# A change to a kernel

A Trainium2 kernel in raw Bass for eight cores. Each change is traced through the code before it is run; then its result is given, and at the end why.

## The inputs

From the reference program:

~~~python
kernel_name = 'mk_recurrent_d1_jaxref_1024_9f5075'
def setup_inputs(seed: int = 0):
    np.random.seed(seed)
    _w = jnp.asarray
    def _L0_attn_setup():
        import jax, jax.numpy as jnp
        import numpy as np
        DECAY_MIN = 0.9
        DECAY_MAX = 0.999
        def _reference_tuple_inner(x, Wq, Wk, Wv, Wo, bo, Wg, bg, decay_param):
            B, L, D = x.shape
            M = Wq.shape[1]
            decay = DECAY_MIN + jax.nn.sigmoid(decay_param) * (DECAY_MAX - DECAY_MIN)
            q = x @ Wq
            k = x @ Wk
            v = x @ Wv
            gates = jax.nn.sigmoid(x @ Wg + bg)[..., 0]
            S0 = jnp.zeros((B, M, M), x.dtype)
            def scan_fn(S, inp):
                q_t, k_t, v_t, g_t = inp
                gk = k_t * g_t[:, None]
                gv = v_t * g_t[:, None]
                S = decay * S + gk[:, :, None] * gv[:, None, :]
                out_t = jnp.einsum('bd,bde->be', q_t, S)
                return (S, out_t)
            S_final, outs = jax.lax.scan(scan_fn, S0, (q.transpose(1, 0, 2), k.transpose(1, 0, 2), v.transpose(1, 0, 2), gates.T))
            outs = outs.transpose(1, 0, 2)
            y = outs @ Wo + bo
            return (y, S_final)
        key = jax.random.key(seed)
        ks = jax.random.split(key, 6)
        B, L, D, M = (8, 4096, 1024, 64)
        s = 0.02
        return {'x': jax.random.normal(ks[0], (B, L, D), jnp.float32), 'Wq': jax.random.normal(ks[1], (D, M), jnp.float32) * s, 'Wk': jax.random.normal(ks[2], (D, M), jnp.float32) * s, 'Wv': jax.random.normal(ks[3], (D, M), jnp.float32) * s, 'Wo': jax.random.normal(ks[4], (M, D), jnp.float32) * s, 'bo': jnp.zeros((D,), jnp.float32), 'Wg': jax.random.normal(ks[5], (D, 1), jnp.float32) * s, 'bg': jnp.zeros((1,), jnp.float32), 'decay_param': jnp.full((1,), 0.5, jnp.float32)}
    _L0_attn_in = _L0_attn_setup()
    def _L0_ffn_setup():
        import jax, jax.numpy as jnp
        import numpy as np
        DIM = 1024
        HIDDEN = 3072
        SCALE = 1.0 / 127.0
        def _dequant(w_int, dtype):
            return w_int.astype(dtype) * jnp.asarray(SCALE, dtype)
        key = jax.random.key(seed)
        k_x, k_g, k_u, k_d = jax.random.split(key, 4)
        x = jax.random.normal(k_x, (4, 2048, DIM), dtype=jnp.float32)
        w_gate = jax.random.randint(k_g, (HIDDEN, DIM), -127, 128, dtype=jnp.int32)
        w_up = jax.random.randint(k_u, (HIDDEN, DIM), -127, 128, dtype=jnp.int32)
        w_down = jax.random.randint(k_d, (DIM, HIDDEN), -127, 128, dtype=jnp.int32)
        return {'x': x, 'w_gate': w_gate, 'w_up': w_up, 'w_down': w_down}
    _L0_ffn_in = _L0_ffn_setup()
    _d = {
        "L0_attn_x": _L0_attn_in["x"],
        "L0_attn_Wq": _L0_attn_in["Wq"],
        "L0_attn_Wk": _L0_attn_in["Wk"],
        "L0_attn_Wv": _L0_attn_in["Wv"],
        "L0_attn_Wo": _L0_attn_in["Wo"],
        "L0_attn_bo": _L0_attn_in["bo"],
        "L0_attn_Wg": _L0_attn_in["Wg"],
        "L0_attn_bg": _L0_attn_in["bg"],
        "L0_attn_decay_param": _L0_attn_in["decay_param"],
        "L0_ffn_w_gate": _L0_ffn_in["w_gate"],
        "L0_ffn_w_up": _L0_ffn_in["w_up"],
        "L0_ffn_w_down": _L0_ffn_in["w_down"],
    }
    _x0 = _d["L0_attn_x"]
    _d["L0_attn_x"] = jax.random.normal(jax.random.fold_in(jax.random.key(seed), 1), (4, 4096, 1024), dtype=_x0.dtype)
    del _x0
    return _d
~~~

## The kernel

This version passes the check below. Parts that the changes do not touch are left out, as marked.

~~~python
import numpy as np
import ml_dtypes
from contextlib import ExitStack
import concourse.bass as bass
import concourse.mybir as mybir
from concourse.bass_utils import run_bass_kernel_spmd
F32 = mybir.dt.float32
F16 = mybir.dt.float16
BF16 = mybir.dt.bfloat16
I32 = mybir.dt.int32
AF = mybir.ActivationFunctionType
OP = mybir.AluOpType
D = 1024
M = 64
H = 3072
N = 2048
NH = N // 2
NCH = N // 128
HCH = NCH // 2
NDC = D // 128
NHC = H // 128
WC = 194
NXS = 4
NGU = 5
NPAIR = NHC // 2
NCST = 64 + 192 + 4 + NCH + 2
QS = float(np.float32(1.0 / 127.0))
EPS = 1e-5
DECAY_MIN, DECAY_MAX = 0.9, 0.999
SIDE = ("tr", "cw", "kvg", "qkT", "px", "S0", "score", "recur")
PLAIN = [(0, 0), (1, 0), (0, 1), (1, 1)]
def stage_order():
    order = [("x_load", i) for i in range(NXS)]
    order += [("decay_0", 0), ("stats", 0), ("stats", 1), ("norm", 0), ("gu_load", 0),
              ("stats", 2), ("norm", 1), ("tr", 0), ("wa_load", 0),
              ("stats", 3), ("norm", 2), ("gu_load", 1), ("tr", 1), ("norm", 3),
              ("tr", 2), ("tr", 3), ("decay_1", 0)]
    order += [("x_load", i) for i in range(4, 8)]
    order += [("plain", 0), ("stats", 4), ("gu_load", 2), ("norm", 4), ("h", 0),
              ("stats", 5), ("gu_load", 3), ("norm", 5), ("stats", 6)]
    order += [("plain", 1), ("tr", 4), ("kvg", 0), ("norm", 6), ("h", 1), ("stats", 7),
              ("tr", 5), ("kvg", 1), ("norm", 7), ("tr", 6), ("kvg", 2),
              ("gu_load", 4), ("tr", 7), ("kvg", 3)]
    order += [("plain", 2), ("TS_0", 1), ("h", 2), ("kvg", 4), ("px_load", 0)]
    order += [("plain", 3), ("h", 3), ("TS_1", 1), ("kvg", 5), ("decay_2", 0)]
    slots = [[] for _ in range(4 * NPAIR)]
    slots[4] = [("kvg", 6), ("px_load", 1), ("cw", 0)]
    slots[5] = [("kvg", 7)]
    slots[7] = [("gates_0", 0)]
    slots[9] = [("gates_1", 0)]
    slots[12] = [("kvs_v", 0)]
    slots[16] = [("kvs_k", 0)]
    for i in range(16):
        slots[5 + 2 * i].append(("px_sq", i))
        slots[7 + 2 * i].append(("px", i))
        if i % 2 == 1 and i // 2 + 2 < 8:
            slots[7 + 2 * i].append(("px_load", i // 2 + 2))
    for c in range(HCH):
        slots[10 + 2 * c].append(("qkT", c))
    slots[38] += [("px_gates_0", 0)]
    slots[40] += [("px_gates_1", 0)]
    slots[41] += [("px_gates_2", 0)]
    slots[43] += [("S0", 0)]
    slots[44] += [("res_load", 0), ("res_load", 1)]
    for k in range(5):
        slots[43 + k] += [("score", k), ("mask", k)]
        if k > 0:
            slots[43 + k].append(("recur", k - 1))
    for pos in range(4, 4 * NPAIR):
        order.append(("win", pos))
        order += [("wd_load", n) for n in range(NHC) if 6 + n * 3 // 2 == pos]
        order += slots[pos]
    order += [("x_load", 8 + i) for i in range(NXS)]
    between = [[("recur", 4)], [("norm", 8), ("stats", 9), ("recur", 5), ("tr", 8)],
               [("norm", 10), ("x_load", 14), ("stats", 11), ("recur", 6), ("tr", 10)],
               [("norm", 12), ("stats", 13), ("recur", 7), ("tr", 12)],
               [("norm", 14), ("stats", 15), ("tr", 14), ("kvg", 9)],
               [("kvg", 11), ("kvg", 12), ("TS_0", 12)], [("kvg", 14), ("TS_1", 12)], [("qkT", 8)]]
    behind = [[("score", 5), ("mask", 5), ("stats", 8)],
              [("norm", 9), ("x_load", 12), ("x_load", 13), ("stats", 10), ("score", 6), ("mask", 6), ("tr", 9)],
              [("norm", 11), ("x_load", 15), ("stats", 12), ("score", 7), ("mask", 7), ("tr", 11)],
              [("norm", 13), ("stats", 14), ("tr", 13), ("kvg", 8)],
              [("norm", 15), ("tr", 15), ("kvg", 10)], [("kvg", 13)], [("kvg", 15)], [("qkT", 9)]]
    for i in range(HCH):
        if i >= 2:
            order.append(("res_load", i))
        order.append(("down_0", i))
        if i > 0:
            order.append(("final_1", i - 1))
        order += between[i] + [("down_1", i), ("final_0", i)] + behind[i]
    order.append(("final_1", HCH - 1))
    slots = [[] for _ in range(4 * NPAIR)]
    for c in range(2, HCH):
        slots[c].append(("qkT", 8 + c))
    slots[2].append(("gates_0", 1))
    slots[4].append(("gates_1", 1))
    slots[6].append(("kvs_v", 1))
    slots[7].append(("kvs_k", 1))
    for k in range(HCH):
        slots[12 + 3 * k] += [("score", 8 + k), ("mask", 8 + k)]
        slots[14 + 3 * k] += [("recur", 8 + k)]
    for pos in range(4 * NPAIR):
        order += [("win", 4 * NPAIR + pos)] + slots[pos]
    for i in range(HCH):
        order += [("res_load", 8 + i), ("down_0", 8 + i)]
        if i > 0:
            order.append(("final_1", 7 + i))
        order += [("down_1", 8 + i), ("final_0", 8 + i)]
    order.append(("final_1", 15))
    return order
def build_nc():
    nc = bass.Bass("TRN2", target_bir_lowering=False)
    xpfm = nc.dram_tensor("xpfm", [8, 128, NDC * 256], F32, kind="ExternalInput").ap()
    xtm = nc.dram_tensor("xtm", [N, D], F32, kind="ExternalInput").ap()
    wall = nc.dram_tensor("wall", [128, NDC * WC], F32, kind="ExternalInput").ap()
    wob = nc.dram_tensor("wob", [M + 1, D], F32, kind="ExternalInput").ap()
    wgu = nc.dram_tensor("wgu", [NHC, 128, 2048], I32, kind="ExternalInput").ap()
    wdt = nc.dram_tensor("wdt", [NHC, 128, 1024], I32, kind="ExternalInput").ap()
    cst = nc.dram_tensor("cst", [128, NCST], F32, kind="ExternalInput").ap()
    out = nc.dram_tensor("out", [N, D], F32, kind="ExternalOutput").ap()
    order = stage_order()
    with ExitStack() as stack:
        E_ = stack.enter_context
        sb = lambda name, shape, dt: E_(nc.sbuf_tensor(name, shape, dt))
        xnT = sb("xnT", [128, NDC * NH], F16)
        wd = sb("wd", [128, NHC * 1024], BF16)
        hT = sb("hT", [128, NHC * NH], BF16)
        gu = [sb(f"gu{i}", [128, 2048], F16) for i in range(NGU)]
        xs = [sb(f"xs{i}", [128, D], F32) for i in range(NXS)]
        xnt = [sb(f"xnt{i}", [128, D], F16) for i in range(2)]
        xpsq = [sb(f"xpsq{i}", [128, NDC * 128], BF16) for i in range(2)]
        S_w = [sb(f"S_w{i}", [128, 1024], F16) for i in range(4)]
        m5 = [sb(f"m5_{i}", [128, 512], F32) for i in range(2)]
        wa = sb("wa", [128, NDC * WC], BF16)
# ... lines 135 to 174 left out
        bank = [E_(nc.psum_tensor(f"bank{i}", [128, 512], F32)) for i in range(8)]
        W_A, W_B, W_D = bank[4:6], bank[0:2], bank[2:4]
        sem = lambda name: E_(nc.semaphore(name))
        ld_const = sem("ld_const")
        ld_wa = sem("ld_wa")
        ld_wo = sem("ld_wo")
        ld_x = [sem(f"ld_x{i}") for i in range(NXS)]
        ld_xp = [sem(f"ld_xp{i}") for i in range(2)]
        ld_gate = [sem(f"ld_gate{i}") for i in range(NGU)]
        ld_up = [sem(f"ld_up{i}") for i in range(NGU)]
        ld_wd = sem("ld_wd")
        ld_res = [sem(f"ld_res{i}") for i in range(2)]
# ... lines 187 to 200 left out
        pe_m4 = sem("pe_m4")
        pe_m5 = sem("pe_m5")
        pe_m6 = sem("pe_m6")
        pe_m7 = sem("pe_m7")
        pe_down = sem("pe_down")
        pe_wo = sem("pe_wo")
        act_norm = sem("act_norm")
        act_xnT = sem("act_xnT")
        act_qkT = sem("act_qkT")
# ... lines 210 to 234 left out
        dve_T = sem("dve_T")
        dve_S = sem("dve_S")
        dve_add = sem("dve_add")
        dve_h = sem("dve_h")
# ... lines 239 to 246 left out
        def xnT_by_act(i):
            return i % 4 == 0
        def xnT_done(i):
            if xnT_by_act(i):
                return act_xnT, sum(xnT_by_act(j) for j in range(i + 1))
            return dve_xnT, sum(not xnT_by_act(j) for j in range(i + 1))
        def read_out(stage, i):
            if stage == "tr":
                return xnT_done(i)
            sem_of = {"cw": dve_cw, "kvg": dve_kvg, "qkT": act_qkT, "px": dve_px, "S0": dve_S0,
                      "score": dve_mask, "recur": dve_state}
            return sem_of[stage], i + 1
        side_bank, side_free, at = {}, {}, [None, None]
        for n, unit in enumerate(u for u in order if u[0] in SIDE and not (u[0] == "tr" and u[1] < 4)):
            side_bank[unit] = bank[6 + n % 2]
            if at[n % 2]:
                side_free[unit] = read_out(*at[n % 2])
            at[n % 2] = unit
        for i in range(4):
            side_bank["tr", i] = bank[2 + i]
        def gu_loads(idx):
            return 16 * (idx // NGU + 1)
        def hcols(hc, n0, n):
            return slice(hc * NH + n0, hc * NH + n0 + n)
        block = stack.enter_context(nc.Block())
        @block.tensor
        def _(pe):
            def plain(k):
                hc, nh = PLAIN[k]
                buf = gu[hc % NGU]
                gate, up = bank[2 * (k % 3)], bank[2 * (k % 3) + 1]
                if nh == 0:
                    pe.wait_ge(ld_gate[hc % NGU], gu_loads(hc))
                if hc == 0:
                    pe.wait_ge(*xnT_done(nh * 4))
# ... lines 282 to 290 left out
                if nh == 0:
                    pe.wait_ge(ld_up[hc % NGU], gu_loads(hc))
                for dc in range(NDC):
                    mm = pe.matmul(out=up[:], lhsT=buf[:, 1024 + dc * 128:1024 + (dc + 1) * 128],
                                   rhs=xnT[:, dc * NH + nh * 512:dc * NH + nh * 512 + 512],
                                   start=(dc == 0), stop=(dc == NDC - 1))
                mm.then_inc(pe_up, 1)
            def product(out, weight, moving, start):
                for d in range(4):
                    mm = pe.matmul(out=out[:], lhsT=weight(d), rhs=moving(d), start=(start and d == 0),
                                   stop=(d == 3), skip_group_check=True)
                return mm
            def win(k):
                g, q = k // 4, k % 4
                w, half, first = g - 1, g // NPAIR, g in (1, NPAIR)
                buf = [gu[(2 * g + i) % NGU] for i in range(2)]
                A = lambda m, r, c: lambda d: buf[r - 1][:, m * 1024 + (4 * c - 4 + d) * 128:
                                                         m * 1024 + (4 * c - 3 + d) * 128]
                B = lambda r, c: lambda d: xnT[:, (4 * r - 4 + d) * NH + (c - 1) * 512:
                                               (4 * r - 4 + d) * NH + c * 512]
                S = lambda i, m: lambda d: S_w[i - 1][:, m * 512 + d * 128:m * 512 + (d + 1) * 128]
                T = lambda i: lambda d: T_w[i - 1][:, d * 512:(d + 1) * 512]
                if q == 0:
                    if first:
                        pe.wait_ge(ld_gate[2 * g % NGU], gu_loads(2 * g))
                        pe.wait_ge(ld_up[2 * g % NGU], gu_loads(2 * g))
                    if g == NPAIR:
                        pe.wait_ge(dve_sg, 15)
                    else:
                        pe.wait_ge(act_silu, 4 * g)
                    product(W_A[0], A(0, 1, 1), B(1, 1), True).then_inc(pe_m1, 1)
                    if first:
                        pe.wait_ge(dve_S, 4 * w + 1)
                    product(W_D[0], S(1, 0), T(1), True).then_inc(pe_m5, 1)
                    if g == NPAIR:
                        pe.wait_ge(dve_sg, 16)
                    else:
                        pe.wait_ge(dve_h, 4 * g)
                    product(W_A[1], A(1, 1, 1), B(1, 1), True).then_inc(pe_m1, 1)
                    product(W_D[1], S(1, 1), T(1), True).then_inc(pe_m5, 1)
                elif q == 1:
                    if first:
                        pe.wait_ge(dve_S, 4 * w + 2)
                    pe.wait_ge(act_seed, 4 * w + 1)
                    product(W_A[0], S(2, 0), T(2), False).then_inc(pe_m6, 1)
                    product(W_B[0], A(0, 1, 2), B(2, 1), False).then_inc(pe_m2, 1)
                    pe.wait_ge(act_seed, 4 * w + 3)
                    product(W_A[1], S(2, 1), T(2), False).then_inc(pe_m6, 1)
                    product(W_B[1], A(1, 1, 2), B(2, 1), False).then_inc(pe_m2, 1)
                elif q == 2:
                    if first:
                        pe.wait_ge(dve_S, 4 * w + 4)
                    pe.wait_ge(dve_add, 4 * w + 1)
                    product(W_A[0], S(3, 0), T(3), False).then_inc(pe_m7, 1)
                    product(W_D[0], S(4, 0), B(2, 2), False).then_inc(pe_m3, 1)
                    pe.wait_ge(dve_add, 4 * w + 2)
                    product(W_A[1], S(3, 1), T(3), False).then_inc(pe_m7, 1)
                else:
                    if first:
                        pe.wait_ge(dve_T, 4 * half + 4)
                    pe.wait_ge(dve_add, 4 * w + 3)
                    product(W_A[0], A(0, 2, 2), T(4), False).then_inc(pe_m4, 1)
                    product(W_D[1], S(4, 1), B(2, 2), False).then_inc(pe_m3, 1)
                    pe.wait_ge(dve_add, 4 * w + 4)
                    product(W_A[1], A(1, 2, 2), T(4), False).then_inc(pe_m4, 1)
            def down(i, dh):
                for hc in range(NHC):
                    if i % 8 == 0 and dh == 0 and hc == NHC - 2:
                        pe.wait_ge(dve_h, (i // 8 + 1) * 4 * NPAIR)
                    mm = pe.matmul(out=bank[2 * (i % 2) + dh][:],
                                   lhsT=hT[:, hcols(hc, (i % 8) * 128, 128)],
                                   rhs=wd[:, hc * 1024 + dh * 512:hc * 1024 + dh * 512 + 512],
                                   start=(hc == 0), stop=(hc == NHC - 1))
                mm.then_inc(pe_down, 1)
            def down_0(i):
                if i == 0:
                    pe.wait_ge(ld_wd, 16 * NHC)
                if i % 8 >= 2:
                    pe.wait_ge(act_final, 2 * (i - 2) + 2)
                down(i, 0)
            def down_1(i):
                if i == 0:
                    pe.wait_ge(ld_wo, 16)
                if i % 8 >= 1:
                    pe.wait_ge(dve_sg, 2 * i)
                pe.wait_ge(dve_state, i + 1)
                for dh in range(2):
                    mm = pe.matmul(out=bank[4 + dh][:], lhsT=outsa[:, (i % 8) * 128:(i % 8 + 1) * 128],
                                   rhs=wo[:, dh * 512:(dh + 1) * 512], start=True, stop=True)
                mm.then_inc(pe_wo, 1)
                down(i, 1)
            pe.wait_ge(ld_const, 16)
            for stage, i in order:
                ps = side_bank.get((stage, i))
                if (stage, i) in side_free:
                    pe.wait_ge(*side_free[stage, i])
                if stage == "tr":
                    pe.wait_ge(act_norm, i + 1)
                    for dc in range(NDC):
                        mm = pe.transpose(out=ps.bitcast(F16)[:, dc * 128:(dc + 1) * 128],
                                          in_=xnt[i % 2][:, dc * 128:(dc + 1) * 128],
                                          identity=id16)
                    mm.then_inc(pe_tr, 1)
                elif stage == "cw":
                    pe.wait_ge(ld_wa, 16)
                    for dc in range(NDC):
                        mm = pe.matmul(out=ps[:, 0:129], lhsT=mean_w,
                                       rhs=wa[:, dc * WC:dc * WC + 129],
                                       start=(dc == 0), stop=(dc == NDC - 1))
                    mm.then_inc(pe_cw, 1)
                elif stage == "kvg":
                    pe.wait_ge(*xnT_done(i))
                    for dc in range(NDC):
                        c0 = dc * NH + (i % 8) * 128
                        mm = pe.matmul(out=ps[:, 0:WC], lhsT=xnT[:, c0:c0 + 128],
                                       rhs=wa[:, dc * WC:(dc + 1) * WC],
                                       start=(dc == 0), stop=(dc == NDC - 1))
                    mm.then_inc(pe_kvg, 1)
                elif stage == "qkT":
                    c = i % 8
                    pe.wait_ge(dve_kvg, i + 1)
                    pe.transpose(out=ps.bitcast(BF16)[0:M, 0:128], in_=qtk[:, c * 64:(c + 1) * 64],
                                 identity=idb)
                    pe.transpose(out=ps.bitcast(BF16)[0:M, 128:256],
                                 in_=kv[:, c * 128:c * 128 + 64],
                                 identity=idb).then_inc(pe_qkT, 1)
                elif stage == "px":
                    t, c0 = i // 2, i % 2 * 1024
                    if i % 2 == 0:
                        pe.wait_ge(ld_xp[t % 2], 16 * (t // 2 + 1))
                    for dc in range(NDC):
                        pe.matmul(out=ps[:, 0:130], lhsT=xp[t % 2][:, c0 + dc * 128:c0 + (dc + 1) * 128],
# ... lines 423 to 443 left out
                elif stage == "recur":
# ... lines 445 to 448 left out
                    if i == 0:
                        pe.wait_ge(dve_S0, 1)
                    else:
                        pe.wait_ge(dve_state, i)
                    v_c = kvs[:, c * 128 + 64:(c + 1) * 128]
# ... lines 454 to 456 left out
                    pe.matmul(out=ps[0:M, 128:192], lhsT=kvs[:, c * 128:c * 128 + 64], rhs=v_c,
                              start=True, stop=True).then_inc(pe_recur, 1)
                elif stage == "plain":
                    plain(i)
                elif stage == "win":
                    win(i)
                elif stage == "down_0":
                    down_0(i)
                elif stage == "down_1":
                    down_1(i)
        @block.vector
        def _(v):
            def B_blk(r, c):
                return bass.AP(xnT, (4 * r - 4) * NH + (c - 1) * 512, [[NDC * NH, 128], [NH, 4], [1, 512]])
            def A_blk(g, r, c):
                return bass.AP(gu[(2 * g + r - 1) % NGU], (4 * c - 4) * 128,
                               [[2048, 128], [1024, 2], [1, 512]])
            def wait_weights(g, r):
                idx = 2 * g + r - 1
                v.wait_ge(ld_gate[idx % NGU], gu_loads(idx))
                v.wait_ge(ld_up[idx % NGU], gu_loads(idx))
            def S1(g):
                wait_weights(g, 2)
                v.tensor_tensor(out=S_w[0][:], in0=A_blk(g, 2, 1), in1=A_blk(g, 2, 2),
                                op=OP.add).then_inc(dve_S, 1)
            def S2(g):
                wait_weights(g, 1)
                v.wait_ge(dve_S, 4 * (g - 1) + 1)
                v.tensor_tensor(out=S_w[1][:], in0=S_w[0][:], in1=A_blk(g, 1, 1),
                                op=OP.subtract).then_inc(dve_S, 1)
            def S3(g):
                v.tensor_tensor(out=S_w[2][:], in0=A_blk(g, 1, 1), in1=A_blk(g, 2, 1),
                                op=OP.subtract).then_inc(dve_S, 1)
            def S4(g):
                v.wait_ge(dve_S, 4 * (g - 1) + 2)
                v.tensor_tensor(out=S_w[3][:], in0=A_blk(g, 1, 2), in1=S_w[1][:],
                                op=OP.subtract).then_inc(dve_S, 1)
            def h_of(g, r, c, up, silu):
                v.scalar_tensor_tensor(out=hT[:, hcols((2 * g + r - 1) % NHC, (c - 1) * 512, 512)],
                                       in0=up, scalar=QS, in1=silu, op0=OP.mult,
                                       op1=OP.mult).then_inc(dve_h, 1)
            v.memset(econst[:], float(np.exp(-1.0)))
            v.memset(outsa[M:M + 1, :], 1.0)
            v.memset(mhalf[:], -0.5).then_inc(dve_const, 1)
            for stage, i in order:
                ps = side_bank.get((stage, i))
                if stage == "stats":
                    v.wait_ge(ld_x[i % NXS], 16 * (i // NXS + 1))
                    v.bn_stats(out=bst[i % 2][:, 0:6], in_=xs[i % NXS][:, 0:512])
                    v.bn_stats(out=bst[i % 2][:, 6:12],
                               in_=xs[i % NXS][:, 512:1024]).then_inc(dve_bst, 1)
                    v.wait_ge(dve_bst, i + 1)
                    v.bn_aggr(out=mv[:, 2 * i:2 * i + 2], in_=bst[i % 2][:]).then_inc(dve_mv, 1)
                    v.wait_ge(dve_mv, i + 1)
                    v.tensor_scalar(out=ve[:, i:i + 1], in0=mv[:, 2 * i + 1:2 * i + 2], scalar1=EPS,
                                    scalar2=None, op0=OP.add).then_inc(dve_ve, 1)
                elif stage == "norm":
                    v.wait_ge(pool_rs, i + 1)
                    v.scalar_tensor_tensor(out=nb[:, i:i + 1], in0=mv[:, 2 * i:2 * i + 1], scalar=-1.0,
                                           in1=rs[:, i:i + 1], op0=OP.mult,
                                           op1=OP.mult).then_inc(dve_nb, 1)
                elif stage == "tr" and not xnT_by_act(i):
                    v.wait_ge(pe_tr, i + 1)
                    v.tensor_copy(out=bass.AP(xnT, (i % 8) * 128, [[NDC * NH, 128], [NH, NDC], [1, 128]]),
                                  in_=ps.bitcast(F16)[:]).then_inc(dve_xnT, 1)
                elif stage == "decay_1":
                    v.wait_ge(pool_dec, 1)
                    v.tensor_scalar(out=dtmp[1][:], in0=dtmp[0][:], scalar1=1.0, scalar2=None,
# ... lines 525 to 531 left out
                elif stage == "cw":
                    v.wait_ge(pe_cw, 1)
                    v.tensor_copy(out=cwn[:], in_=ps[:, 0:129]).then_inc(dve_cw, 1)
                elif stage == "kvg":
                    c = i % 8
                    if i == 0:
# ... lines 538 to 561 left out
                elif stage in ("kvs_v", "kvs_k"):
                    half_of = lambda t, c0: bass.AP(t, c0, [[HCH * 128, 128], [128, HCH], [1, 64]])
                    per_token = lambda t: bass.AP(t, 8 * i, [[NCH, 128], [1, HCH], [0, 64]])
                    if stage == "kvs_v":
                        v.wait_ge(dve_gate, 3 * i + 3)
                        v.tensor_tensor(out=half_of(kvs, 64), in0=half_of(kv, 64), in1=per_token(g8),
                                        op=OP.mult)
                    else:
                        v.tensor_tensor(out=half_of(kvs, 0), in0=half_of(kv, 0), in1=per_token(gw8),
                                        op=OP.mult).then_inc(dve_kvs, 1)
# ... lines 572 to 598 left out
                elif stage == "px_gates_1":
# ... lines 600 to 603 left out
                    v.tensor_scalar(out=t16[0][:], in0=t16[3][:], scalar1=bgb, scalar2=None,
                                    op0=OP.add).then_inc(dve_pzn, 1)
                elif stage == "px_gates_2":
                    v.wait_ge(pool_pe, 1)
                    v.wait_ge(pool_pw, 2)
# ... lines 609 to 651 left out
                elif stage == "TS_0":
# ... lines 653 to 657 left out
                    v.tensor_tensor(out=T_w[0], in0=B_blk(1, 2), in1=B_blk(1, 1),
                                    op=OP.subtract).then_inc(dve_T, 1)
                    S1(i)
                    v.wait_ge(dve_T, 4 * half + 1)
                    v.tensor_tensor(out=T_w[1], in0=B_blk(2, 2), in1=T_w[0],
                                    op=OP.subtract).then_inc(dve_T, 1)
                    S2(i)
                elif stage == "TS_1":
                    half = i // NPAIR
                    v.tensor_tensor(out=T_w[2], in0=B_blk(2, 2), in1=B_blk(1, 2),
                                    op=OP.subtract).then_inc(dve_T, 1)
                    S3(i)
                    S4(i)
                    v.wait_ge(dve_T, 4 * half + 2)
                    v.tensor_tensor(out=T_w[3], in0=B_blk(2, 1), in1=T_w[1],
                                    op=OP.subtract).then_inc(dve_T, 1)
                elif stage == "win":
                    g, q = i // 4, i % 4
                    w = g - 1
                    following = g % NPAIR != NPAIR - 1
                    if q == 1:
                        if following:
                            v.wait_ge(pe_m5, 2 * w + 2)
                            S1(g + 1)
                        for m in range(2):
                            v.wait_ge(act_seed, 4 * w + 2 * m + 2)
                            v.wait_ge(pe_m6, 2 * w + m + 1)
                            v.tensor_tensor(out=W_D[m][:], in0=W_A[m][:], in1=m5[m][:],
                                            op=OP.add).then_inc(dve_add, 1)
                        if following:
                            S2(g + 1)
                        v.wait_ge(act_silu, 4 * g + 1)
                        v.wait_ge(pe_m2, 2 * w + 2)
                        h_of(g, 1, 1, W_B[1][:], sg[0])
                    elif q == 2:
                        for m in range(2):
                            v.wait_ge(pe_m7, 2 * w + m + 1)
                            v.tensor_tensor(out=m5[m][:], in0=W_A[m][:], in1=m5[m][:],
                                            op=OP.add).then_inc(dve_add, 1)
                        if following:
                            S3(g + 1)
                    elif q == 3:
                        v.wait_ge(act_silu, 4 * g + 2)
                        v.wait_ge(dve_add, 4 * w + 4)
                        h_of(g, 2, 2, m5[1][:], sg[1])
                        v.wait_ge(act_silu, 4 * g + 3)
                        v.wait_ge(pe_m3, 2 * w + 2)
                        h_of(g, 1, 2, W_D[1][:], sg[2])
                        v.wait_ge(act_silu, 4 * g + 4)
                        v.wait_ge(pe_m4, 2 * w + 2)
                        h_of(g, 2, 1, W_A[1][:], sg[0])
                        if following:
                            S4(g + 1)
                elif stage in ("final_0", "final_1"):
                    dh = int(stage == "final_1")
                    cols = slice(dh * 512, (dh + 1) * 512)
                    v.wait_ge(act_final, 2 * i + dh + 1)
                    if dh == 0:
                        v.wait_ge(pe_wo, i + 1)
                        v.wait_ge(ld_res[i % 2], 16 * (i // 2 + 1))
                    v.tensor_tensor(out=gf[:, cols], in0=gf[:, cols], in1=bank[4 + dh][:],
                                    op=OP.mult).then_inc(dve_sg, 1)
                    v.wait_ge(dve_sg, 2 * i + dh + 1)
                    v.tensor_tensor(out=xr[i % 2][:, cols], in0=gf[:, cols],
                                    in1=xr[i % 2][:, cols], op=OP.add).then_inc(dve_res, 1)
        @block.scalar
        def _(s):
            s.dma_start(out=con[:], in_=cst).then_inc(ld_const, 16)
            s.wait_ge(dve_const, 1)
            s.activation(out=tscr[:], in_=mhalf[:], func=AF.Silu)
            for stage, i in order:
                ps = side_bank.get((stage, i))
                if stage == "norm":
                    s.wait_ge(dve_nb, i + 1)
                    if i >= 2:
                        s.wait_ge(pe_tr, i - 1)
                    s.activation(out=xnt[i % 2][:], in_=xs[i % NXS][:], func=AF.Identity,
                                 scale=rs[:, i:i + 1], bias=nb[:, i:i + 1]).then_inc(act_norm, 1)
                elif stage == "tr" and xnT_by_act(i):
                    s.wait_ge(pe_tr, i + 1)
                    s.activation(out=bass.AP(xnT, (i % 8) * 128, [[NDC * NH, 128], [NH, NDC], [1, 128]]),
# ... lines 739 to 744 left out
                elif stage == "px_sq":
# ... lines 746 to 750 left out
                    s.activation(out=xpsq[i % 2][:], in_=xp[t % 2][:, i % 2 * 1024:i % 2 * 1024 + 1024],
                                 func=AF.Square).then_inc(act_pxsq, 1)
                elif stage == "plain":
                    s.wait_ge(pe_gate, i + 1)
                    if i >= 2:
# ... lines 756 to 758 left out
                elif stage == "win":
                    g, q = i // 4, i % 4
                    w = g - 1
                    if q == 0:
                        for m in range(2):
                            s.wait_ge(pe_m1, 2 * w + m + 1)
                            s.activation(out=W_B[m][:], in_=W_A[m][:],
                                         func=AF.Copy).then_inc(act_seed, 1)
                            s.wait_ge(pe_m5, 2 * w + m + 1)
                            s.activation(out=m5[m][:], in_=W_D[m][:],
                                         func=AF.Copy).then_inc(act_seed, 1)
# ... lines 770 to 773 left out
                    elif q == 2:
# ... lines 775 to 778 left out
                        s.activation(out=sg[2], in_=W_D[0][:], func=AF.Silu,
                                     scale=QS).then_inc(act_silu, 1)
                    else:
                        s.wait_ge(pe_m4, 2 * w + 1)
                        s.activation(out=sg[0], in_=W_A[0][:], func=AF.Silu,
                                     scale=QS).then_inc(act_silu, 1)
                elif stage in ("final_0", "final_1"):
                    dh = int(stage == "final_1")
                    s.wait_ge(pe_down, 2 * i + dh + 1)
                    if i >= 1:
                        s.wait_ge(dve_res, 2 * i + dh - 1)
                    s.activation(out=gf[:, dh * 512:(dh + 1) * 512],
                                 in_=bank[2 * (i % 2) + dh][:], func=AF.Silu,
                                 scale=QS).then_inc(act_final, 1)
        @block.gpsimd
        def _(g):
            def load_gu(idx):
                buf, hc = gu[idx % NGU], idx % NHC
                g.dma_start(out=buf[:, 0:1024],
                            in_=wgu[hc][:, 0:1024]).then_inc(ld_gate[idx % NGU], 16)
                g.dma_start(out=buf[:, 1024:2048],
                            in_=wgu[hc][:, 1024:2048]).then_inc(ld_up[idx % NGU], 16)
            for stage, i in order:
                if stage == "gu_load":
                    load_gu(i)
                elif stage == "wa_load":
                    g.dma_start(out=wa[:], in_=wall).then_inc(ld_wa, 16)
                elif stage == "decay_0":
                    g.wait_ge(ld_const, 16)
                    g.wait_ge(dve_const, 1)
                    g.tensor_tensor(out=dtmp[0][:], in0=econst[:], in1=decb,
                                    op=OP.pow).then_inc(pool_dec, 1)
                elif stage == "decay_1":
                    g.wait_ge(dve_dcy, 3)
                    g.tensor_tensor(out=pw[:, 0:4], in0=bass.AP(dcy, 0, [[1, 128], [0, 4]]),
                                    in1=pexp[:, 0:4], op=OP.pow).then_inc(pool_pw, 1)
                elif stage == "decay_2":
                    g.tensor_tensor(out=pw[:, 4:4 + NCH], in0=bass.AP(dcy, 0, [[1, 128], [0, NCH]]),
                                    in1=pexp[:, 4:4 + NCH], op=OP.pow).then_inc(pool_pw, 1)
                elif stage == "stats":
                    g.wait_ge(dve_ve, i + 1)
                    g.tensor_tensor(out=rs[:, i:i + 1], in0=ve[:, i:i + 1], in1=mhalf[:],
                                    op=OP.pow).then_inc(pool_rs, 1)
                elif stage == "gates_0":
                    g.wait_ge(dve_zn, i + 1)
# ... lines 824 to 839 left out
                elif stage == "wd_load":
                    if i == 0:
                        g.dma_start(out=wo[:], in_=wob).then_inc(ld_wo, 16)
                    g.dma_start(out=wd[:, i * 1024:(i + 1) * 1024], in_=wdt[i]).then_inc(ld_wd, 16)
                elif stage == "plain" and i >= 2:
                    g.wait_ge(pe_up, i + 1)
                    load_gu(i + 3)
                elif stage == "win":
                    pair, w = i // 4, i // 4 - 1
                    if i % 4 == 1 and 2 * pair + 5 < 2 * NHC:
                        g.wait_ge(pe_m2, 2 * w + 2)
                        g.wait_ge(dve_S, 4 * w + 4)
                        load_gu(2 * pair + 5)
                    elif i % 4 == 3 and 2 * pair + 6 < 2 * NHC:
                        g.wait_ge(pe_m4, 2 * w + 2)
                        load_gu(2 * pair + 6)
        @block.sync
        def _(y):
            for stage, i in order:
                if stage == "x_load":
                    if 8 <= i < 12:
                        y.wait_ge((pe_m5, pe_m6, pe_m7, pe_m4)[i - 8], 2 * (NPAIR - 1))
                    elif i >= NXS:
                        y.wait_ge(act_norm, 4 if i < 8 else i - NXS + 1)
                    y.dma_start(out=xs[i % NXS][:],
                                in_=xtm[i * 128:(i + 1) * 128, :]).then_inc(ld_x[i % NXS], 16)
                elif stage == "res_load":
                    if i == 0:
                        y.wait_ge(pe_px, NCH)
                        y.wait_ge(act_pxsq, NCH)
                    if i >= 2:
                        y.wait_ge(st_out[i % 2], 32 * (i // 2))
                    y.dma_start(out=xr[i % 2][:],
                                in_=xtm[i * 128:(i + 1) * 128, :]).then_inc(ld_res[i % 2], 16)
                elif stage in ("final_0", "final_1"):
                    dh = int(stage == "final_1")
                    cols = slice(dh * 512, (dh + 1) * 512)
                    y.wait_ge(dve_res, 2 * i + dh + 1)
                    y.dma_start(out=out[i * 128:(i + 1) * 128, cols],
                                in_=xr[i % 2][:, cols]).then_inc(st_out[i % 2], 16)
            y.wait_ge(st_out[0], 32 * 8)
            y.wait_ge(st_out[1], 32 * 8)
    return nc
_CACHE = {}
def _get_nc():
    if "nc" not in _CACHE:
        nc = build_nc()
        nc.finalize()
        _CACHE["nc"] = nc
    return _CACHE["nc"]
def make_in_maps(L0_attn_x, L0_attn_Wq, L0_attn_Wk, L0_attn_Wv, L0_attn_Wo,
# ... lines 891 to 933 left out
    for core in range(8):
        b, hf = core // 2, core % 2
        xs = np.ascontiguousarray(x[b, hf * N:(hf + 1) * N, :])
        if hf == 1:
            xp = np.ascontiguousarray(
                x[b, 0:N, :].T.reshape(NDC, 128, 8, 2, 128).transpose(2, 1, 3, 0, 4)
                .reshape(8, 128, NDC * 256))
        else:
            xp = np.zeros((8, 128, NDC * 256), f32)
        in_maps.append({
# ... lines 944 to 957 left out
    for core in range(8):
# ... lines 959 to 962 left out
~~~

## The check

Each version is built for the chip and then run in the instruction-level simulator with its race detector on. The run must end, and the outputs must be finite and agree with the reference within bounds. A version can fail by a data race, a semaphore race, a deadlock, NaN or inf, wrong values, a read of memory that it has not written, or a refusal by the build. The simulator fills memory that was never written with NaN and refuses most reads of bytes that still belong to an earlier tile.

## Change 1, to the kernel above

~~~diff
--- before.py
+++ after.py
@@ -31,16 +31,15 @@
 PLAIN = [(0, 0), (1, 0), (0, 1), (1, 1)]
 def stage_order():
     order = [("x_load", i) for i in range(NXS)]
-    order += [("decay_0", 0), ("stats", 0), ("stats", 1), ("norm", 0), ("gu_load", 0),
-              ("stats", 2), ("norm", 1), ("tr", 0), ("wa_load", 0),
-              ("stats", 3), ("norm", 2), ("gu_load", 1), ("tr", 1), ("norm", 3),
-              ("tr", 2), ("tr", 3), ("decay_1", 0)]
-    order += [("x_load", i) for i in range(4, 8)]
-    order += [("plain", 0), ("stats", 4), ("gu_load", 2), ("norm", 4), ("h", 0),
+    order += [("decay_0", 0), ("gu_load", 0), ("stats", 0), ("wa_load", 0), ("stats", 1), ("norm", 0),
+              ("x_load", 4), ("gu_load", 1), ("stats", 2), ("norm", 1), ("x_load", 5), ("tr", 0),
+              ("stats", 3), ("norm", 2), ("x_load", 6), ("tr", 1), ("norm", 3), ("x_load", 7),
+              ("decay_1", 0), ("tr", 2), ("tr", 3), ("gu_load", 2)]
+    order += [("kvg", 0), ("plain", 0), ("stats", 4), ("norm", 4), ("h", 0),
               ("stats", 5), ("gu_load", 3), ("norm", 5), ("stats", 6)]
-    order += [("plain", 1), ("tr", 4), ("kvg", 0), ("norm", 6), ("h", 1), ("stats", 7),
-              ("tr", 5), ("kvg", 1), ("norm", 7), ("tr", 6), ("kvg", 2),
-              ("gu_load", 4), ("tr", 7), ("kvg", 3)]
+    order += [("plain", 1), ("tr", 4), ("kvg", 1), ("norm", 6), ("h", 1), ("stats", 7),
+              ("tr", 5), ("kvg", 2), ("norm", 7), ("tr", 6), ("kvg", 3),
+              ("gu_load", 4), ("tr", 7)]
     order += [("plain", 2), ("TS_0", 1), ("h", 2), ("kvg", 4), ("px_load", 0)]
     order += [("plain", 3), ("h", 3), ("TS_1", 1), ("kvg", 5), ("decay_2", 0)]
     slots = [[] for _ in range(4 * NPAIR)]
@@ -59,7 +58,7 @@
         slots[10 + 2 * c].append(("qkT", c))
     slots[38] += [("px_gates_0", 0)]
     slots[40] += [("px_gates_1", 0)]
-    slots[41] += [("px_gates_2", 0)]
+    slots[42] += [("px_gates_2", 0)]
     slots[43] += [("S0", 0)]
     slots[44] += [("res_load", 0), ("res_load", 1)]
     for k in range(5):
@@ -319,8 +318,7 @@
                     else:
                         pe.wait_ge(act_silu, 4 * g)
                     product(W_A[0], A(0, 1, 1), B(1, 1), True).then_inc(pe_m1, 1)
-                    if first:
-                        pe.wait_ge(dve_S, 4 * w + 1)
+                    pe.wait_ge(dve_S, 4 * w + 1)
                     product(W_D[0], S(1, 0), T(1), True).then_inc(pe_m5, 1)
                     if g == NPAIR:
                         pe.wait_ge(dve_sg, 16)
@@ -329,8 +327,7 @@
                     product(W_A[1], A(1, 1, 1), B(1, 1), True).then_inc(pe_m1, 1)
                     product(W_D[1], S(1, 1), T(1), True).then_inc(pe_m5, 1)
                 elif q == 1:
-                    if first:
-                        pe.wait_ge(dve_S, 4 * w + 2)
+                    pe.wait_ge(dve_S, 4 * w + 2)
                     pe.wait_ge(act_seed, 4 * w + 1)
                     product(W_A[0], S(2, 0), T(2), False).then_inc(pe_m6, 1)
                     product(W_B[0], A(0, 1, 2), B(2, 1), False).then_inc(pe_m2, 1)
@@ -676,16 +673,11 @@
                     w = g - 1
                     following = g % NPAIR != NPAIR - 1
                     if q == 1:
-                        if following:
-                            v.wait_ge(pe_m5, 2 * w + 2)
-                            S1(g + 1)
                         for m in range(2):
                             v.wait_ge(act_seed, 4 * w + 2 * m + 2)
                             v.wait_ge(pe_m6, 2 * w + m + 1)
                             v.tensor_tensor(out=W_D[m][:], in0=W_A[m][:], in1=m5[m][:],
                                             op=OP.add).then_inc(dve_add, 1)
-                        if following:
-                            S2(g + 1)
                         v.wait_ge(act_silu, 4 * g + 1)
                         v.wait_ge(pe_m2, 2 * w + 2)
                         h_of(g, 1, 1, W_B[1][:], sg[0])
@@ -694,12 +686,13 @@
                             v.wait_ge(pe_m7, 2 * w + m + 1)
                             v.tensor_tensor(out=m5[m][:], in0=W_A[m][:], in1=m5[m][:],
                                             op=OP.add).then_inc(dve_add, 1)
-                        if following:
-                            S3(g + 1)
                     elif q == 3:
                         v.wait_ge(act_silu, 4 * g + 2)
                         v.wait_ge(dve_add, 4 * w + 4)
                         h_of(g, 2, 2, m5[1][:], sg[1])
+                        if following:
+                            v.wait_ge(pe_m5, 2 * w + 2)
+                            S1(g + 1)
                         v.wait_ge(act_silu, 4 * g + 3)
                         v.wait_ge(pe_m3, 2 * w + 2)
                         h_of(g, 1, 2, W_D[1][:], sg[2])
@@ -707,6 +700,8 @@
                         v.wait_ge(pe_m4, 2 * w + 2)
                         h_of(g, 2, 1, W_A[1][:], sg[0])
                         if following:
+                            S2(g + 1)
+                            S3(g + 1)
                             S4(g + 1)
                 elif stage in ("final_0", "final_1"):
                     dh = int(stage == "final_1")
@@ -800,6 +795,8 @@
                             in_=wgu[hc][:, 1024:2048]).then_inc(ld_up[idx % NGU], 16)
             for stage, i in order:
                 if stage == "gu_load":
+                    if i == 0:
+                        g.wait_ge(ld_x[0], 16)
                     load_gu(i)
                 elif stage == "wa_load":
                     g.dma_start(out=wa[:], in_=wall).then_inc(ld_wa, 16)
@@ -860,7 +857,7 @@
                     if 8 <= i < 12:
                         y.wait_ge((pe_m5, pe_m6, pe_m7, pe_m4)[i - 8], 2 * (NPAIR - 1))
                     elif i >= NXS:
-                        y.wait_ge(act_norm, 4 if i < 8 else i - NXS + 1)
+                        y.wait_ge(act_norm, i - NXS + 1)
                     y.dma_start(out=xs[i % NXS][:],
                                 in_=xtm[i * 128:(i + 1) * 128, :]).then_inc(ld_x[i % NXS], 16)
                 elif stage == "res_load":
~~~

### Trace

1. The diff, hunk by hunk.
- `stage_order` prologue: `gu_load 0` and `wa_load` come before most stats. `x_load 4..7` are interleaved with the norms, `decay_1` precedes `tr 2`, and `gu_load 2` follows `tr 3`. `kvg 0` moves from after `plain 1` to before `plain 0`; `kvg 1..3` shift. Touches wa, xs, gu and banks 6/7.
- `px_gates_2`: slot 41 to 42.
- PE `win` q0 and q1: the dve_S waits (4w+1, 4w+2) become unconditional.
- DVE `win`: S1(g+1), S2(g+1) and S3(g+1) leave q1 and q2. S1 goes to mid q3; S2 and S3 go to the end of q3, before S4. Touches S_w, gu and dve_S.
- Pool: `gu_load 0` waits ld_x[0] >= 16.
- SP: x_load 4..7 wait `act_norm, i - NXS + 1` instead of 4.

2. xs reuse. x_load 4 overwrites xs[0] once act_norm >= 1. Readers of xs[0] are the two bn_stats of stats 0 and the ACT norm 0. Norm 0 waits dve_nb 1. That comes from an instruction waiting pool_rs 1, which follows dve_ve 1, dve_mv 1 and dve_bst 1. x_load 7 waits act_norm 4 and likewise covers xs[3]. Both readers are covered by `act_norm, i - NXS + 1`.

3. Pool's new wait on ld_x[0]. Could x_load 4, a second increment of that semaphore, meet it? x_load 4 needs act_norm 1, which needs pool_rs 1, which Pool issues after `g.wait_ge(ld_x[0], 16)`. Only x_load 0 can satisfy the wait. SP issues it with no condition, so there is no cycle.

4. Side banks. The first side unit is now kvg 0 on bank 6, then tr 4 on bank 7 and kvg 1 on bank 6 with a wait on dve_kvg 1. tr 0..3 use banks 2..5 and plain 0 uses banks 0 and 1, so kvg 0 conflicts with neither. The map is rebuilt from `order`, so the free waits follow the new order.

5. `decay_1` earlier. DVE waits pool_dec 1 (Pool's decay_0 is first in Pool's stream), and Pool waits dve_dcy 3 from that DVE stage. Neither printed wait depends on tr 2 or tr 3. Part of the DVE body is left out. No cycle appears in the printed lines.

6. kvg 0 reads wa on PE. Who waits for the load? The PE branch is printed whole: `pe.wait_ge(*xnT_done(i))`, then matmuls with `rhs=wa[:, dc * WC:(dc + 1) * WC]`. The only printed ld_wa wait is under `cw`, at slot 4, later than kvg 0. Before the change kvg 0 stood behind plain 0 and plain 1, and plain's body is partly left out, so a wait there could have covered it. Now kvg 0 precedes plain 0. PE has then waited ld_const, act_norm 1..4 and act_xnT 1. Tracing act_xnT 1 back: pe_tr 1, act_norm 1, dve_nb 1, pool_rs 1, dve_ve 1. None of the printed links waits ld_wa. Pool only issued the DMA, and issue is not completion. As printed, the wa DMA write and the PE read are unordered. A left-out DVE or ACT line could still hold a wait, so this is a strong suspicion.

7. WAR on S_w for g=1 (w=0), building S(2). S1 overwrites S_w[0]; its readers on PE are the m5 products, covered by `v.wait_ge(pe_m5, 2 * w + 2)` = 2. S2 overwrites S_w[1], read by the m6 products; DVE waited pe_m6 2 in q1. S3 overwrites S_w[2], with pe_m7 2 waited in q2. S4 overwrites S_w[3], with pe_m3 2 waited in q3. All four close.

8. RAW on S_w for g=2 (w=1). q0 waits dve_S 5 = S1(2); q1 waits dve_S 6 = S2(2). q2 waits only dve_add 5, but that increment is DVE's in q1 of g=2, behind S4(2) in DVE's strict FIFO, and S4(2) was the 8th dve_S increment. At g=12, TS_0 and TS_1 give 45..48 and PE waits 45 and 46, and 48 under `first`. At g=23 `following` is false. Counts agree.

9. Those S calls also carried waits: wait_weights. Which wait protects PE's own reads of gu? For g=2, q0 begins with `pe.wait_ge(act_silu, 4 * g)` = 8, then `product(W_A[0], A(0, 1, 1), B(1, 1), True)`. A(0,1,1) reads columns 0..511 of gu[4], the gate half of idx 4. PE waits ld_gate only if `first` (g=1 or 12), or in plain for hc 0 and 1. The only other printed wait for idx 4 is S2(2): `wait_weights(g, 1)`, ld_gate[4] >= 16.

10. Old chain: S2(2) sat in DVE's q1 of g=1, before dve_add 3 in q2. PE's m4 product waits dve_add 3, and the silu of W_A[0] that gives act_silu 8 waits pe_m4 1. So act_silu 8 implied that idx 4 had landed.

11. New chain: S2(2) comes after the last h_of of g=1's q3. act_silu 8 needs pe_m4 1, hence dve_add 3, which precedes even S1(2). The new `pe.wait_ge(dve_S, 4 * w + 1)` stands after the first product, and covers S1 (idx 5, gu[0]) rather than idx 4. The W_A[1] product reads the up half of gu[4] after dve_h 8, an increment also before S2(2). Only q1's dve_S 6 covers idx 4, too late for both.

12. Can another wait close it? Between win 7 and win 8 PE runs px 0 (its printed waits are ld_xp and a bank release by the cw copy at slot 4). gates_0 is not PE work. Could the DMA queue order help, since idx 5 is issued after idx 4? The Trainium skill's DMA page says completion is not ordered between DMAs, and the first product precedes the idx 5 wait anyway. So the DMA write of gu[4] and PE's read may be unordered.

13. Middle trip g=6: idx 12 goes to gu[2], issued by Pool at pair 3, q3. S2(6) now waits for it at the end of g=5's q3, and before its first product PE's g=6 q0 waits act_silu 24 only. The gap may be the same. At g=23, idx 46 in gu[1] repeats it. g=12 is safe through `first`.

14. gu overwrite. At pair 1, q1, load 7 overwrites gu[2] (idx 2) after pe_m2 2 and dve_S 4, so S1..S4 of g=1 are done. At q3, load 8 overwrites gu[3] after pe_m4 2. S1(2) reads idx 5 and S2(2) idx 4, in other buffers, so these close. `px_gates_2` at 42 still precedes S0 at 43; its body is partly left out.

15. Weighing. The gu faults of steps 9 to 13 rest on printed lines and hold for every non-first pair. The wa read of step 6 comes earlier in the run and is probably unordered too. Both are accesses racing a DMA write. The loads may well land early in time, which makes wrong values less likely than a report of unordered accesses. The forecast is a data race, on wa at kvg 0 or else on gu[4] at g=2.

Verdict before the run: it fails with a data race (chance of passing: 6 in 100).

### Result

The version failed with a data race.

~~~text
RaceCondition: Single-core race (core 0)
READ(wa) without proper synchronization with prior op WRITE(wa) that updates ld_wa to 16, but this READ only waited on ld_wa >= 0. The prior op is SDMA packets on SWDGE queue 0 (qPoolDynamic) engines 0,1,2,3,4,5,6,7,8,9,10,11,12,13,14,15 (#2 on engine 0).
Prior Instruction I-5366 :  PL DMACopy out=[dt.bfloat16@wa_set:[[1552, 128], [1, 1552]]] in=[dt.float32@wall_set:[[1552, 128], [1, 1552]]] queue=qPoolDynamic mode=Copy oob_is_err=True cce_op=AluOpType.bypass single_packet=False ant_dge_precooked=False  update:S[ld_wa]+=16
Current Instruction I-84 :  PE Matmult out=[dt.float32@bank6_set:[[512, 128], [1, 194]]] in=[dt.bfloat16@wa_set:[[1552, 128], [1, 194]], dt.float16@xnT_set:[[8192, 128], [1, 128]]] start_tensor_calc=True stop_tensor_calc=False tile_size=(128, 128) tile_position=(0, 0) 
~~~

## Trying a fix

Step 6 found this fault: I-84 is the first matmul of kvg 0 on bank 6, and its `ld_wa >= 0` confirms that no wait covers the DMA I-5366. Steps 9 to 13 found the same slip on `gu`. PE must wait itself, before its first read in each case.

~~~diff
--- before.py
+++ after.py
@@ -311,7 +311,6 @@
                 T = lambda i: lambda d: T_w[i - 1][:, d * 512:(d + 1) * 512]
                 if q == 0:
-                    if first:
-                        pe.wait_ge(ld_gate[2 * g % NGU], gu_loads(2 * g))
-                        pe.wait_ge(ld_up[2 * g % NGU], gu_loads(2 * g))
+                    pe.wait_ge(ld_gate[2 * g % NGU], gu_loads(2 * g))
+                    pe.wait_ge(ld_up[2 * g % NGU], gu_loads(2 * g))
                     if g == NPAIR:
                         pe.wait_ge(dve_sg, 15)
@@ -397,4 +396,6 @@
                     mm.then_inc(pe_cw, 1)
                 elif stage == "kvg":
+                    if i == 0:
+                        pe.wait_ge(ld_wa, 16)
                     pe.wait_ge(*xnT_done(i))
                     for dc in range(NDC):
~~~

The wa load is issued without needing kvg 0, so `ld_wa` 16 is reachable. In each pair both halves of buffer 2g are awaited before q0's products. The next increment of those semaphores is load 2g+5, which Pool issues only after `pe_m2` 2w+2, behind the waits. Buffer 2g+1 stays covered by S1 before `dve_add` 4w+3. The added waits form no cycle in the printed lines. The remaining risk is a left-out line that relied on the old order. Chance of passing: 88 in 100.

The patched version passed the check.

The run confirms that `wa` is now ordered before kvg 0, and nothing in the patched version, which was not run on a chip, was reported. That the `gu` hunk was needed is not proven, as no run tested it alone. The try's "PE must wait itself" is too strict: a wait by another engine also orders the read if it reaches PE through a semaphore before that read. The hunk also orders more than the first product needs: that product reads only the gate half, yet now waits `ld_up` too. That wait could stand before the `W_A[1]` product. The `ld_wa` wait under `cw` is now redundant.

## Why change 1 failed

By the Trainium skill's DMA page, data has landed only at the full count. On SWDGE all 16 engines post a strongly ordered increment, which lands after each engine's earlier writes. Before the change Pool issued `wa_load` before `gu_load 1`, and plain 1, which stood before kvg 0, waited `ld_gate[1]` for 16. That count likely covered wa. A chip could read stale or partly loaded weights, so it is exposed too.

The trace in hindsight. The forecast of the trace was right. Step 6 decided it, and the result settles its doubt about left-out lines.

Step 11 is false in "Only q1's dve_S 6 covers idx 4, too late for both". `dve_S` 5 precedes the `W_A[1]` product, and S1(2) has waited for idx 5, issued after idx 4 on SWDGE. Step 12's "completion is not ordered between DMAs" is false for this pair: the later full count of 16 covers earlier writes of those engines.

So step 15's "hold for every non-first pair" is false for the `W_A[1]` product, and can hold only for the first product, which precedes that wait. No run tested whether the first product raced: the run stopped at wa, the engine of `px_load` is left out, and px 0 waits `ld_xp`. The patched version closes the question, since PE waits for both halves of buffer 2g before that product in each pair.

To carry over. When a stage order moves a consumer of a DMA-loaded buffer earlier, find what orders it after that load, for example its own wait, another engine's wait passed on through a semaphore, or the full count of a later load on the same SWDGE queue (on HWDGE a later load's full count need not cover it). Then see whether the moved consumer now precedes that wait.
